# A change to a kernel

A Trainium2 kernel in Tile. Each change is traced through the code before it is run; then its result is given, and at the end why.

## The inputs

From the reference program:

~~~python
kernel_name = 'mk_flamingo_gated_d4_seqx_r4_a2a067'
~~~

The reference program's inputs, by name, type and shape:

~~~text
x: float32 [16, 128, 256]
ctx_1024: float32 [16, 128, 256]
fside_Bx1xSxS2_0: float32 [16, 1, 128, 128]
mask_BxSxS2_bk0: bool [16, 128, 128]
mask_BxS2_bk0: bool [16, 128]
g_xattn: float32 [4]
g_ffn: float32 [4]
L0_xattn_Wq: float32 [256, 256]
L0_xattn_bq: float32 [256]
L0_xattn_Wk: float32 [256, 256]
L0_xattn_bk: float32 [256]
L0_xattn_Wv: float32 [256, 256]
L0_xattn_bv: float32 [256]
L0_xattn_Wo: float32 [256, 256]
L0_xattn_bo: float32 [256]
L0_ffn_router_w: float32 [8, 256]
L0_ffn_gate_w: float32 [8, 704, 256]
L0_ffn_up_w: float32 [8, 704, 256]
L0_ffn_down_w: float32 [8, 256, 704]
L1_xattn_Wq: float32 [256, 256]
L1_xattn_bq: float32 [256]
L1_xattn_Wk: float32 [256, 256]
L1_xattn_bk: float32 [256]
L1_xattn_Wv: float32 [256, 256]
L1_xattn_bv: float32 [256]
L1_xattn_Wout: float32 [256, 256]
L1_xattn_bout: float32 [256]
L1_ffn_gate_w: float32 [8, 256]
L1_ffn_gate_bias: float32 [8]
L1_ffn_w1: float32 [8, 512, 256]
L1_ffn_w2: float32 [8, 256, 512]
L1_ffn_w3: float32 [8, 512, 256]
L1_ffn_sw1: float32 [512, 256]
L1_ffn_sw2: float32 [256, 512]
L1_ffn_sw3: float32 [512, 256]
L2_xattn_Wq: float32 [256, 256]
L2_xattn_bq: float32 [256]
L2_xattn_Wk: float32 [256, 256]
L2_xattn_bk: float32 [256]
L2_xattn_Wv: float32 [256, 256]
L2_xattn_bv: float32 [256]
L2_xattn_Wo: float32 [256, 256]
L2_xattn_bo: float32 [256]
L2_ffn_phi_w: float32 [2048, 256]
L2_ffn_phi_b: float32 [2048]
L2_ffn_expert_w: float32 [64, 256, 256]
L2_ffn_expert_b: float32 [64, 256]
L3_xattn_W_Q: float32 [256, 1024]
L3_xattn_W_K: float32 [256, 1024]
L3_xattn_W_V: float32 [256, 1024]
L3_xattn_W_O: float32 [1024, 256]
L3_ffn_Wq: float32 [256, 512]
L3_ffn_bq: float32 [512]
L3_ffn_bn_gamma: float32 [64]
L3_ffn_bn_beta: float32 [64]
L3_ffn_sub_key0: float32 [32, 32]
L3_ffn_sub_key1: float32 [32, 32]
L3_ffn_expert_down: float32 [256, 256]
L3_ffn_expert_up: float32 [256, 256]
~~~

## The kernel

This version passes the check below. Parts that the changes do not touch are left out, as marked.

~~~python
from contextlib import ExitStack
import numpy as np
import concourse.bacc as bacc
import concourse.bass as bass
import concourse.tile as tile
from concourse import mybir
from concourse._compat import with_exitstack
from concourse.bass_utils import run_bass_kernel_spmd
from concourse.masks import make_identity
F32 = mybir.dt.float32
I32 = mybir.dt.int32
BF16 = mybir.dt.bfloat16
AF = mybir.ActivationFunctionType
ALU = mybir.AluOpType
AX = mybir.AxisListType
P = 128
B, S, D = 16, 128, 256
NH = 16
NG, GT = 4, 512
# ... lines 20 to 22 left out
WSLOT = 4352
NBLK0 = B * S // P + 7
NBLK1 = 2 * B * S // P + 7
@with_exitstack
def flamingo_gated(ctx: ExitStack, tc: tile.TileContext, a, out):
# ... lines 28 to 34 stand in the diff
    psum = ctx.enter_context(tc.tile_pool(name="psum", bufs=8, space=bass.MemoryType.PSUM))
    def bank(name):
# ... lines 37 to 47 stand in the diff
    nc.scalar.activation(gates, gates, AF.Tanh)
    def gate_x(layer):
        return gates[:, layer : layer + 1]
    def gate_f(layer):
        return gates[:, 4 + layer : 5 + layer]
    ident = const.tile([P, P], F32, name="ident")
# ... lines 54 to 58 left out
    before = const.tile([P, P], F32, name="before")
# ... lines 60 to 64 left out
        nc.gpsimd.iota(i, pattern=[[step, n]], base=0, channel_multiplier=0)
# ... lines 66 to 70 left out
    tiles = counting(2 * B, P, "tiles")
    parti = const.tile([P, 1], I32, name="parti")
    nc.gpsimd.iota(parti, pattern=[[0, 1]], base=0, channel_multiplier=1)
    part = const.tile([P, 1], F32, name="part")
# ... lines 75 to 77 left out
    parity = const.tile([P, 2], F32, name="parity")
# ... lines 79 to 83 left out
    nc.gpsimd.iota(sparei, pattern=[[P, NBLK1]], base=2 * B * S + 1, channel_multiplier=1)
# ... lines 85 to 88 left out
    results = [tc.dram_tile([(2 * B + n) * S, D], F32, name=f"results{i}") for i, n in enumerate((NBLK0, NBLK1))]
    def load_slot(src, cols, name, queue=nc.sync):
        t = wp.tile([P, WSLOT], F32, tag="w", name=name)
        queue.dma_start(out=t[:, 0:cols], in_=src)
# ... lines 93 to 106 stand in the diff
    ctxT = {}
    def load_context(g):
        t = ctxp.tile([P, 2, GT], F32, tag="ctxT", name="ctxT")
# ... lines 110 to 115 stand in the diff
        nc.gpsimd.tensor_scalar(ve, src, eps, 1.0, ALU.add, ALU.mult)
        nc.gpsimd.tensor_tensor(dst, ve, nhalf.to_broadcast([P, n]), ALU.pow)
    def mean_rstd(src, eps=1e-5):
        st = small.tile([P, 6], F32, tag="st", name="st")
        nc.vector.bn_stats(out=st, in_=src)
        mv = small.tile([P, 2], F32, tag="mv", name="mv")
# ... lines 122 to 133 left out
    def layernorm_T(b, dst, keep=None):
        xn = keep
        if xn is None:
            xn = row.tile([P, D], F32, tag="xn", name="xn")
        layernorm(b, xn)
        transposed(xn, dst)
    def add_gated(b, ps, gate):
        nc.vector.scalar_tensor_tensor(xb[b], ps, gate, xb[b], ALU.mult, ALU.add)
    def pipeline(n, *stages):
        for t in range(n + len(stages) - 1):
# ... lines 144 to 296 stand in the diff
                nc.gpsimd.memset(v[:, :, :, 16:32], 0.0)
                vbuf.append(v)
            kTs, qTs, xnTs, probs, outs = {}, {}, {}, {}, {}
            def keys(b):
                g = b // G
                at = b * S % GT
                if at == 0:
                    load_context((b * S // GT + 1) % NG)
                cT = ctxT[b * S // GT][:, :, at : at + gt]
                kT = gp.tile([P, 2, 2, gt], F32, tag="kT", name="kT")
                pk = bank("pk")
# ... lines 308 to 314 stand in the diff
                    for i in range(2):
                        nc.scalar.activation(
                            kT[:, c, i, :], pk[:, c * gt : (c + 1) * gt], AF.Identity,
                            bias=bk[:, i, c : c + 1], scale=parity[:, i : i + 1],
                        )
                kTs[g] = kT
                pv = bank("pv")
# ... lines 322 to 327 left out
                for i in range(G):
                    nc.vector.tensor_tensor(
                        vbuf[g % 2][:, i].rearrange("p h (s d) -> p h s d", d=16)[:, :, 0:3:2, :],
                        pv[:, i * D : (i + 1) * D].rearrange("p (h s d) -> p h s d", s=2, d=16),
                        w["bv"].rearrange("p (h s d) -> p h s d", s=2, d=16), ALU.add,
                    )
            def queries(g):
                qT = gp.tile([P, 2, gt], F32, tag="qT", name="qT")
                pq = bank("pq")
# ... lines 337 to 343 stand in the diff
                    nc.scalar.activation(
# ... lines 345 to 354 stand in the diff
                if half == 0:
                    probs[b] = [None] * 4
                slot = (2 * half, 2 * half + 1)
                banks = {j: bank(f"sc{j}") for j in slot}
# ... lines 359 to 365 left out
                for j in slot:
                    sc = banks[j].rearrange("p (c k) -> p c k", c=4)
                    e = ap.tile([P, 4, S], F32, tag="e", name="e", bufs=8)
                    if bias is not None:
                        nc.vector.tensor_tensor(e, sc, added[b][0].unsqueeze(1).to_broadcast([P, 4, S]), ALU.add)
                        sc = e
                    mx = small.tile([P, 4], F32, tag="mx", name="mx")
# ... lines 373 to 376 left out
            def normalise(b):
                for e in probs[b]:
                    rec = small.tile([P, 4], F32, tag="rec", name="rec")
                    nc.vector.tensor_reduce(rec, e, AX.X, ALU.add)
                    nc.vector.reciprocal(rec, rec)
                    if bias is not None:
                        nc.vector.tensor_scalar(rec, rec, added[b][1], None, ALU.mult)
                    nc.gpsimd.tensor_tensor(e, e, rec.unsqueeze(2).to_broadcast([P, 4, S]), ALU.mult)
            def turn(b, half):
                for j in (2 * half, 2 * half + 1):
                    e = probs[b][j]
                    pe = bank("pe")
                    for c in range(4):
                        nc.tensor.transpose(pe[:, c * P : (c + 1) * P], e[:, c, :], ident)
                    eT = ap.tile([P, 4, S], F32, tag="eT", name="eT", bufs=6)
                    nc.scalar.copy(eT, pe.rearrange("p (c q) -> p c q", c=4))
                    probs[b][j] = eT
# ... lines 394 to 405 left out
                oT = ap.tile([P, 2, S], F32, tag="oT", name="oT")
                nc.scalar.copy(oT, av[:, 0:256].rearrange("p (c t) -> p c t", c=2))
                outs[b] = oT
            def output(b):
                oT = outs.pop(b)
                po = bank("po")
                for k in range(2):
                    nc.tensor.matmul(po[:, 0:D], lhsT=oT[:, k, :], rhs=wo[:, k, :], start=(k == 0), stop=(k == 1))
                add_gated(b, po[:, 0:D], gate_x(layer))
                nc.gpsimd.tensor_tensor(xb[b], xb[b], tgbo, ALU.add)
# ... lines 416 to 439 left out
        xnT = {}
        def norm(b):
            g, i = divmod(b, 4)
            if i == 0:
                xnT[g] = xtp.tile([P, 2, GT], F32, tag="xnT", name="xnT")
            layernorm_T(b, xnT[g][:, :, i * S : (i + 1) * S], keep[b] if keep is not None else None)
# ... lines 446 to 453 left out
    class Routing:
# ... lines 455 to 479 left out
        def fill(self, pool, nblk, cum):
# ... lines 481 to 512 left out
            at = pool.tile([P, n, B], F32, name="at")
# ... lines 514 to 547 left out
            tok = pool.tile([P, nblk], I32, name="tok")
# ... lines 549 to 556 left out
            nc.vector.tensor_tensor(
                past, end[:, 8:16].unsqueeze(1).to_broadcast([P, nblk, 8]),
                count[:, 0:nblk].unsqueeze(2).to_broadcast([P, nblk, 8]), ALU.is_le,
            )
            expert = pool.tile([P, nblk], F32, name="expert")
            nc.vector.tensor_reduce(expert, past, AX.X, ALU.add)
# ... lines 563 to 569 stand in the diff
        table = src.rearrange("e p c -> (e p) c")
        cuts = [(i0, min(256, inter - i0)) for i0 in range(0, inter, 256)]
        with ExitStack() as es:
            mp = es.enter_context(tc.tile_pool(name=f"moe{layer}", bufs=2))
            weights, tokens, hidden, hiddenT = {}, {}, {}, {}
            def fetch(out, of, rows, j):
                nc.gpsimd.indirect_dma_start(
                    out=out, out_offset=None, in_=of,
                    in_offset=bass.IndirectOffsetOnAxis(ap=rows[:, j : j + 1], axis=0),
                )
# ... lines 580 to 600 left out
                sg = mp.tile([P, 256], F32, tag="sg", name="sg", bufs=3)
# ... lines 602 to 605 left out
                hT = mp.tile([P, nic, P], F32, tag="hT", name="hT")
# ... lines 607 to 619 left out
            def down(j):
                wd = weights.pop(j)[:, 4 * inter : width].rearrange("p (c d) -> p c d", c=nic)
                hT = hiddenT.pop(j)
                pd = bank("pd")
# ... lines 624 to 630 left out
                i = nc.gpsimd.indirect_dma_start(
                    out=results[layer], in_=y, in_offset=None,
                    out_offset=bass.IndirectOffsetOnAxis(ap=routing.target[:, j : j + 1], axis=0),
                )
                tc.declare_no_dep(i.ins, group=f"results{layer}", reason="each row of results is written once")
                tc.add_to_no_dep_group(f"results{layer}", i.ins)
# ... lines 637 to 642 stand in the diff
                    turn_hidden(t - 1)
                if 0 <= t + 1 < nblk:
                    turn_tokens(t + 1)
                if 0 <= t < nblk:
                    for cut in cuts[1:]:
# ... lines 648 to 666 stand in the diff
            for e in range(n_exp):
                t = load_slot(src[e], 4 * inter + nic * D, f"we{layer}_{e}")
                wg = t[:, 0 : 2 * inter].rearrange("p (c i) -> p c i", c=2)
                wu = t[:, 2 * inter : 4 * inter].rearrange("p (c i) -> p c i", c=2)
                wd = t[:, 4 * inter : 4 * inter + nic * D].rearrange("p (c d) -> p c d", c=nic)
                for g in range(NG):
                    hT = mp.tile([P, nic, GT], F32, tag="hT", name="hT")
                    for ic in range(nic):
                        m = min(P, inter - ic * P)
                        cols = slice(ic * P, ic * P + m)
                        pg = bank("pg")
                        pu = bank("pu")
                        for k in range(2):
                            nc.tensor.matmul(pg[0:m, :], lhsT=wg[:, k, cols], rhs=xnT[g][:, k, :], start=(k == 0), stop=(k == 1))
                        for k in range(2):
                            nc.tensor.matmul(pu[0:m, :], lhsT=wu[:, k, cols], rhs=xnT[g][:, k, :], start=(k == 0), stop=(k == 1))
                        sg = mp.tile([P, GT], F32, tag="sg", name="sg", bufs=3)
                        nc.scalar.activation(sg[0:m, :], pg[0:m, :], AF.Silu)
                        nc.vector.tensor_tensor(hT[0:m, ic, :], sg[0:m, :], pu[0:m, :], ALU.mult)
                    for i in range(4):
                        b = 4 * g + i
                        pd = bank("pd")
                        for ic in range(nic):
                            m = min(P, inter - ic * P)
                            nc.tensor.matmul(
                                pd[:, 0:D], lhsT=hT[0:m, ic, i * S : (i + 1) * S], rhs=wd[0:m, ic, :],
                                start=(ic == 0), stop=(ic == nic - 1),
                            )
                        add_gated(b, pd[:, 0:D], weight(b, e))
    def attention_ffn0():
        with tc.tile_pool(name="r0", bufs=1) as rp:
            wr = rp.tile([P, 2, 8], F32, name="wr0")
            nc.sync.dma_start(out=wr, in_=a["rw0"])
            routing = Routing(0, rp, 1, NBLK0, wr)
            vals = [rp.tile([P, 16], F32, tag=f"lg{i}", name=f"lg{i}") for i in range(2)]
            for t in vals:
                nc.gpsimd.memset(t, SENT)
            def route(b):
                xn = row.tile([P, D], F32, tag="xn", name="xn")
                xT = rp.tile([P, 2, P], F32, tag="rT", name="rT", bufs=2)
                layernorm_T(b, xT, xn)
                nc.sync.dma_start(out=normed[0][b * S : (b + 1) * S, :], in_=xn)
                nc.vector.tensor_copy(vals[b % 2][:, 0:8], routing.logits(b, xT))
                routing.choose(b, vals[b % 2])
# ... lines 711 to 718 stand in the diff
            gb = rp.tile([P, 8], F32, name="gb1")
            nc.sync.dma_start(out=gb, in_=broadcast(a["gb1"], 8))
            routing = Routing(1, rp, 2, NBLK1, wr)
# ... lines 722 to 728 stand in the diff
                if i == 0:
                    xnT[g] = xtp.tile([P, 2, GT], F32, tag="xnT", name="xnT")
                xn = row.tile([P, D], F32, tag="xn", name="xn")
                xT = xnT[g][:, :, i * S : (i + 1) * S]
                layernorm_T(b, xT, xn)
# ... lines 734 to 743 left out
                nc.vector.tensor_scalar(lg, lg, tot, None, ALU.mult)
                nc.vector.tensor_tensor(vals[b % 2][:, 0:8], lg, gb, ALU.add)
                routing.choose(b, vals[b % 2])
                nc.vector.tensor_scalar(lg, lg, gate_f(1), None, ALU.mult)
                for t, m in zip(weights, routing.masks):
# ... lines 749 to 766 stand in the diff
            phi = load_slot(a["phi"], 4096, "phi")[:, 0:4096].rearrange("p (c n) -> p c n", c=2)
            yt = [yp.tile([P, 2, D], F32, tag=f"yt{c}", name=f"yt{c}") for c in range(8)]
            top = yp.tile([P, B, 2, 32], F32, name="top")
# ... lines 770 to 826 left out
            def fetch(n):
                cw = wp.tile([P, WSLOT], F32, tag="w", name="cw")[:, 0:4096].rearrange("p (i m) -> p i m", i=2)
                nc.sync.dma_start(out=cw, in_=spill[2 * n : 2 * n + 2].rearrange("i p m -> p i m"))
                for i in range(2):
                    cws[2 * n + i] = cw[:, i, :]
# ... lines 832 to 886 left out
            with tc.tile_pool(name="comb", bufs=3) as cp:
# ... lines 888 to 901 left out
                def turn(u):
                    b, q = divmod(u, 4)
                    pt = bank("pt")
                    for c in range(4):
                        nc.tensor.transpose(
                            pt[:, c * P : (c + 1) * P], cws[b][:, (4 * q + c) * P : (4 * q + c + 1) * P], ident
                        )
                    cTs[u] = cp.tile([P, 4, S], F32, tag="cT", name="cT", bufs=5)
                    nc.scalar.copy(cTs[u], pt.rearrange("p (c t) -> p c t", c=4))
# ... lines 911 to 936 left out
    def attention_ffn3():
        norm, xnT = norm_stage()
        attention3(after=[norm])
        with ExitStack() as es:
            kp = es.enter_context(tc.tile_pool(name="pk", bufs=1))
            pp = es.enter_context(tc.tile_pool(name="pw", bufs=2))
# ... lines 943 to 961 left out
            half = kp.tile([P, 1], F32, name="half")
            nc.gpsimd.memset(half, 0.5)
            def inv_norm(dst, sumsq, n):
                nc.gpsimd.tensor_tensor(dst, sumsq, half.to_broadcast([P, n]), ALU.pow)
                nc.vector.tensor_scalar(dst, dst, 1e-12, None, ALU.max)
                nc.vector.reciprocal(dst, dst)
# ... lines 968 to 1005 left out
                t = kp.tile([P, D], F32, tag=f"eh{b}", name="eh")
# ... lines 1007 to 1032 left out
            def score(b):
                q = qT[b // 4][:, :, (b % 4) * S : (b % 4 + 1) * S]
                both = ctxp.tile([P, 2, 4, S], F32, tag="ctxT", name="both")
                q2, qn = both[:, 0], both[:, 1]
                nc.scalar.activation(q2, q, AF.Square, bias=shift, scale=gain)
                nc.scalar.activation(qn, q, AF.Identity, bias=shift, scale=gain)
                pn = bank("pn")
                for c in range(4):
# ... lines 1041 to 1047 stand in the diff
                sc = scored[b % 3]
                nc.scalar.copy(sc[:, :, 0:32], ps.rearrange("p (g k) -> p g k", k=32))
# ... lines 1050 to 1056 stand in the diff
                for h in range(16):
                    nc.vector.max(out=best[:, h, :], in_=sc[:, h, :])
                nc.vector.memset(best[:, :, 4:8], SENT)
                rep = pp.tile([P, 16, 36], F32, tag="rep", name="rep", bufs=1)
# ... lines 1061 to 1068 left out
                wv = w.rearrange("p (h s) k -> p h s k", s=2)
# ... lines 1070 to 1077 left out
                rest = pp.tile([P, 1], F32, tag="rest", name="rest", bufs=3)
# ... lines 1079 to 1084 left out
                picked[b] = pr, rest
            def mix(b):
                pr, rest = picked.pop(b)
                we = bank("we")
                for h in range(8):
# ... lines 1090 to 1100 stand in the diff
                transposed(mixed.pop(b), eT)
                po = bank("po")
                for k in range(2):
                    nc.tensor.matmul(po[:, 0:D], lhsT=eT[:, k, :], rhs=wu[:, k, :], start=(k == 0), stop=(k == 1))
                add_gated(b, po[:, 0:D], gate_f(3))
                nc.sync.dma_start(out=out[b], in_=xb[b])
            for t in range(B + 4):
                if 2 <= t < B + 2:
                    pick(t - 2)
                if t < B:
                    score(t)
                if 3 <= t < B + 3:
# ... lines 1113 to 1119 stand in the diff
                m = rp.tile([P, S], a["mask"].dtype, tag="m", name="m")
                nc.sync.dma_start(out=m, in_=a["mask"][b])
                r = rp.tile([P, S], F32, tag="r", name="r")
                nc.sync.dma_start(out=r, in_=a["rel"][b])
                mf = rp.tile([P, S], F32, tag="mf", name="mf")
                nc.vector.tensor_scalar(mf, m, -1.0, HUGE, ALU.add, ALU.mult)
                f = rp.tile([P, 1], F32, tag="f", name="f")
                nc.vector.tensor_reduce(f, mf, AX.X, ALU.max)
# ... lines 1128 to 1134 stand in the diff
        with tc.tile_pool(name="kpm", bufs=1) as rp:
            m = rp.tile([P, B, S], a["mask_k"].dtype, name="mk")
            nc.sync.dma_start(out=m, in_=a["mask_k"].unsqueeze(0).to_broadcast([P, B, S]))
# ... lines 1138 to 1158 stand in the diff
def _head_slots(w):
    o = np.zeros((*w.shape[:-1], NH, 32), w.dtype)
    o[..., 0:16] = w.reshape(*w.shape[:-1], NH, 16)
    return o.reshape(*w.shape[:-1], NH * 32)
def _attention(wq, bq, wk, bk, wv, wo):
# ... lines 1164 to 1170 left out
def _experts(gate, up, down):
    inter = gate.shape[1]
    nic = -(-inter // P)
# ... lines 1174 to 1180 left out
    shared = [np.concatenate([i[f"L1_ffn_{w}"], i[f"L1_ffn_s{w}"][None]]) for w in ("w1", "w3", "w2")]
# ... lines 1182 to 1185 left out
        ctxT=i["ctx_1024"].reshape(B * S, 2, P).transpose(2, 1, 0),
# ... lines 1187 to 1199 left out
        we1=_experts(*shared),
# ... lines 1201 to 1234 left out
~~~

## The check

Each version is built for the chip and then run in the instruction-level simulator with its race detector on. The run must end, and the outputs must be finite and agree with the reference within bounds. A version can fail by a data race, a semaphore race, a deadlock, NaN or inf, wrong values, a read of memory that it has not written, or a refusal by the build. The simulator fills memory that was never written with NaN and refuses most reads of bytes that still belong to an earlier tile. Tile gives a tile its slot at its first write; tiles of one tag take their slots in the order in which the code first writes them, while other ready work may be reordered; a deadlock over slots is found when the kernel is built.

## Change 1, to the kernel above

~~~diff
--- before.py
+++ after.py
@@ -28,7 +28,7 @@
     nc = tc.nc
     const = ctx.enter_context(tc.tile_pool(name="const", bufs=1))
     resid = ctx.enter_context(tc.tile_pool(name="resid", bufs=1))
-    xtp = ctx.enter_context(tc.tile_pool(name="xtp", bufs=5))
+    xtp = ctx.enter_context(tc.tile_pool(name="xtp", bufs=4))
     wp = ctx.enter_context(tc.tile_pool(name="wp", bufs=4))
     small = ctx.enter_context(tc.tile_pool(name="small", bufs=6))
     row = ctx.enter_context(tc.tile_pool(name="row", bufs=3))
@@ -37,11 +37,11 @@
         return psum.tile([P, 512], F32, tag="ps", name=name)
     def broadcast(ap, n):
         return ap.rearrange("(o n) -> o n", o=1).to_broadcast([P, n])
-    xb = []
-    for b in range(B):
-        t = resid.tile([P, D], F32, tag=f"x{b}", name=f"x{b}")
-        nc.sync.dma_start(out=t, in_=a["x"][b])
-        xb.append(t)
+    xb = [resid.tile([P, D], F32, tag=f"x{b}", name=f"x{b}") for b in range(B)]
+    def load_x(b):
+        nc.sync.dma_start(out=xb[b], in_=a["x"][b])
+    for b in range(2):
+        load_x(b)
     gates = const.tile([P, 8], F32, name="gates")
     nc.sync.dma_start(out=gates[:, 0:4], in_=broadcast(a["g_xattn"], 4))
     nc.sync.dma_start(out=gates[:, 4:8], in_=broadcast(a["g_ffn"], 4))
@@ -93,14 +93,36 @@
         return t
     aw = {}
     def load_attention(layer):
-        t = load_slot(a[f"aw{layer}"], 3592, f"aw{layer}")
+        t = wp.tile([P, WSLOT], F32, tag="w", name=f"aw{layer}")
+        src = a[f"aw{layer}"]
+        nc.sync.dma_start(out=t[:, 0:2560], in_=src[:, 0:2560])
         nc.sync.dma_start(out=t[:, 3592:3848], in_=broadcast(a[f"bv{layer}"], D))
         nc.sync.dma_start(out=t[:, 3848:4104], in_=broadcast(a[f"bo{layer}"], D))
+        wo = t[:, 2560:3072].rearrange("p (c m) -> p c m", c=2)
+        bqk = t[:, 3328:3332].rearrange("p (n c) -> p n c", n=2)
+        for i in range(2):
+            for j in range(4):
+                r = slice(64 * i + 16 * j, 64 * i + 16 * (j + 1))
+                part = src[32 * j : 32 * j + 16, :]
+                nc.sync.dma_start(
+                    out=bqk[r], in_=part[:, 3584:3592].rearrange("p (n c i) -> p n c i", n=2, c=2)[:, :, :, i]
+                )
+                nc.sync.dma_start(
+                    out=wo[r], in_=part[:, 2560:3584].rearrange("p (c i m) -> p c i m", c=2, i=2)[:, :, i, :]
+                )
+        bq = t[:, 3332:3334]
+        nc.vector.tensor_scalar(bq, bqk[:, 0, :], 0.25, None, ALU.mult)
+        bk = t[:, 3336:3340].rearrange("p (i c) -> p i c", i=2)
+        for i in range(2):
+            nc.vector.tensor_scalar(bk[:, i, :], bqk[:, 1, :], parity[:, i : i + 1], None, ALU.mult)
+        tgbo = t[:, 3072:3328]
+        nc.vector.tensor_scalar(tgbo, t[:, 3848:4104], gate_x(layer), None, ALU.mult)
+        wq, wk = (
+            t[:, n * 1024 : (n + 1) * 1024].rearrange("p (k h s) -> p k h s", k=2, s=32)[:, :, :, 0:16] for n in range(2)
+        )
         aw[layer] = dict(
-            slots=t,
-            wv=t[:, 2048:2560].rearrange("p (c m) -> p c m", c=2),
-            bv=t[:, 3592:3848],
-            bo=t[:, 3848:4104],
+            wq=wq, wk=wk, wv=t[:, 2048:2560].rearrange("p (c m) -> p c m", c=2), wo=wo,
+            bq=bq, bk=bk, bv=t[:, 3592:3848], tgbo=tgbo,
         )
     load_attention(0)
     ctxp = ctx.enter_context(tc.tile_pool(name="ctxp", bufs=2))
@@ -110,6 +132,8 @@
         nc.sync.dma_start(out=t, in_=a["ctxT"][:, :, g * GT : (g + 1) * GT])
         ctxT[g] = t
     load_context(0)
+    for b in range(2, B):
+        load_x(b)
     def rsqrt(dst, src, eps):
         n = src.shape[-1]
         ve = small.tile([P, n], F32, tag=f"ve{n}", name="ve")
@@ -144,153 +168,142 @@
             for k, stage in enumerate(stages):
                 if 0 <= t - k < n:
                     stage(t - k)
-    def xattn(layer, dh, weights, scale, per_group, bias=None, after=()):
-        rows = 64
-        nr = P // rows
-        nch = NH // nr
-        hv = min(NH, 512 // dh)
-        gt = per_group * S
-        wq, wk, wv, wo = (weights[k] for k in ("wq", "wk", "wv", "wo"))
+    def xattn64(layer, wqk, wvo, bias, after=()):
+        G = 2
+        gt = G * S
+        wq, wk = (wqk[:, n * 2048 : (n + 1) * 2048].rearrange("p (c m) -> p c m", c=2) for n in range(2))
+        wv = wvo[:, 0:2048].rearrange("p (c m) -> p c m", c=2)
+        wo = wvo[:, 2048:4096].rearrange("p (c m) -> p c m", c=8)
         with ExitStack() as es:
             gp = es.enter_context(tc.tile_pool(name=f"qkv{layer}", bufs=2))
             ap = es.enter_context(tc.tile_pool(name=f"att{layer}", bufs=2))
-            vbuf = []
-            for n in range(2):
-                v = gp.tile([P, per_group, NH, rows], F32, tag=f"v{n}", name="v", bufs=1)
-                vbuf.append(v)
-            groups, probs, outs = {}, {}, {}
-            def project(dst, w, src, c):
-                pj = bank("pj")
+            kTs, qTs, vs, xnTs, probs, oTs = {}, {}, {}, {}, {}, {}
+            def keys(g, c):
+                if c == 0:
+                    if g + 1 < NG:
+                        load_context(g + 1)
+                    kTs[g] = wp.tile([P, WSLOT], F32, tag="w", name="kT")[:, 0:4096].rearrange("p (c t) -> p c t", c=8)
+                pk = bank("pk")
                 for k in range(2):
                     nc.tensor.matmul(
-                        pj[:, 0:gt], lhsT=w[:, k, c * P : (c + 1) * P], rhs=src[:, k, 0:gt],
+                        pk, lhsT=wk[:, k, c * P : (c + 1) * P], rhs=ctxT[g][:, k, :], start=(k == 0), stop=(k == 1)
+                    )
+                nc.scalar.copy(kTs[g][:, c, :], pk)
+            def queries(g, c):
+                if c == 0:
+                    qTs[g] = gp.tile([P, 8, gt], F32, tag="qT", name="qT")
+                pq = bank("pq")
+                for i in range(2):
+                    for k in range(2):
+                        nc.tensor.matmul(
+                            pq[:, i * gt : (i + 1) * gt], lhsT=wq[:, k, (c + i) * P : (c + i + 1) * P],
+                            rhs=xnTs[g][:, k, :], start=(k == 0), stop=(k == 1),
+                        )
+                nc.scalar.copy(qTs[g][:, c : c + 2, :], pq.rearrange("p (c t) -> p c t", c=2))
+            def value_rows(b, n):
+                if n == 0:
+                    vs[b] = gp.tile([P, NH * 64], F32, tag="v", name="v", bufs=3)
+                pv = bank("pv")
+                for k in range(2):
+                    nc.tensor.matmul(
+                        pv, lhsT=ctxT[b // 4][:, k, b % 4 * S : (b % 4 + 1) * S], rhs=wv[:, k, n * 512 : (n + 1) * 512],
                         start=(k == 0), stop=(k == 1),
                     )
-                nc.scalar.copy(dst, pj[:, 0:gt])
-            def prepare(b):
-                if b % per_group:
-                    return
-                at = b * S % GT
-                if at == 0:
-                    load_context((b * S // GT + 1) % NG)
-                cT = ctxT[b * S // GT][:, :, at : at + gt]
-                kT = gp.tile([P, nch, gt], F32, tag="kT", name="kT")
-                for c in range(nch):
-                    project(kT[:, c, :], wk, cT, c)
-                v = vbuf[b // per_group % 2]
-                w = hv * dh
-                for i in range(per_group):
-                    for n in range(NH // hv):
-                        pv = bank("pv")
-                        for k in range(2):
-                            nc.tensor.matmul(
-                                pv[:, 0:w], lhsT=cT[:, k, i * S : (i + 1) * S], rhs=wv[:, k, n * w : (n + 1) * w],
-                                start=(k == 0), stop=(k == 1),
-                            )
-                        dst = v[:, i, n * hv : (n + 1) * hv, 0:dh]
-                        pvv = pv[:, 0:w].rearrange("p (h d) -> p h d", d=dh)
-                        nc.vector.tensor_copy(dst, pvv)
-                xnT = xtp.tile([P, 2, GT], F32, tag="xnT", name="xnT")
-                for i in range(per_group):
-                    layernorm_T(b + i, xnT[:, :, i * S : (i + 1) * S])
-                qT = gp.tile([P, nch, gt], F32, tag="qT", name="qT")
-                for c in range(nch):
-                    project(qT[:, c, :], wq, xnT, c)
-                groups[b // per_group] = (qT, kT, v)
-            def scores(b):
-                qT, kT, _ = groups[b // per_group]
-                tok = slice(b % per_group * S, (b % per_group + 1) * S)
-                add, factor = bias(b) if bias is not None else (None, None)
-                tiles = []
-                for c0 in range(0, nch, 4):
-                    banks = [bank(f"sc{j}") for j in range(nr)]
+                nc.vector.tensor_copy(vs[b][:, n * 512 : (n + 1) * 512], pv)
+            def norm(b):
+                if b % G == 0:
+                    xnTs[b // G] = gp.tile([P, 2, gt], F32, tag="xqT", name="xqT")
+                layernorm_T(b, xnTs[b // G][:, :, b % G * S : (b % G + 1) * S])
+            def scores(b, half):
+                if half == 0:
+                    probs[b] = bias(b), {}
+                qT = qTs[b // G][:, :, b % G * S : (b % G + 1) * S]
+                kT = kTs[b // 4][:, :, b % 4 * S : (b % 4 + 1) * S]
+                banks = [bank(f"sc{j}") for j in range(2)]
+                for c in range(4):
+                    for j in range(2):
+                        r = slice(64 * j, 64 * (j + 1))
+                        nc.tensor.matmul(
+                            banks[j][:, c * P : (c + 1) * P], lhsT=qT[r, 4 * half + c, :], rhs=kT[r, 4 * half + c, :],
+                            start=True, stop=True,
+                        )
+                add, tiles = probs[b]
+                for j in range(2):
+                    e = ap.tile([P, 4, S], F32, tag="e", name="e", bufs=8)
+                    nc.vector.tensor_tensor(
+                        e, banks[j].rearrange("p (c k) -> p c k", c=4), add.unsqueeze(1).to_broadcast([P, 4, S]), ALU.add
+                    )
+                    mx = small.tile([P, 4], F32, tag="mx", name="mx")
+                    nc.vector.tensor_reduce(mx, e, AX.X, ALU.max)
+                    nc.vector.tensor_tensor(e, e, mx.unsqueeze(2).to_broadcast([P, 4, S]), ALU.subtract)
+                    nc.scalar.activation(e, e, AF.Exp, scale=0.125)
+                    tiles[half, j] = e
+            def normalise(b):
+                for e in probs[b][1].values():
+                    rec = small.tile([P, 4], F32, tag="rec", name="rec")
+                    nc.vector.tensor_reduce(rec, e, AX.X, ALU.add)
+                    nc.vector.reciprocal(rec, rec)
+                    nc.gpsimd.tensor_tensor(e, e, rec.unsqueeze(2).to_broadcast([P, 4, S]), ALU.mult)
+            def turn(b, half):
+                tiles = probs[b][1]
+                for j in range(2):
+                    e = tiles[half, j]
+                    pe = bank("pe")
                     for c in range(4):
-                        for j in range(nr):
-                            r = slice(rows * j, rows * j + dh)
-                            nc.tensor.matmul(
-                                banks[j][:, c * P : (c + 1) * P], lhsT=qT[r, c0 + c, tok], rhs=kT[r, c0 + c, tok],
-                                start=True, stop=True,
-                            )
-                    for j in range(nr):
-                        sc = banks[j].rearrange("p (c k) -> p c k", c=4)
-                        e = ap.tile([P, 4, S], F32, tag="e", name="e", bufs=7)
-                        if add is not None:
-                            nc.vector.tensor_tensor(e, sc, add.unsqueeze(1).to_broadcast([P, 4, S]), ALU.add)
-                            sc = e
-                        mx = small.tile([P, 4], F32, tag="mx", name="mx")
-                        nc.vector.tensor_reduce(mx, sc, AX.X, ALU.max)
-                        nc.vector.tensor_tensor(e, sc, mx.unsqueeze(2).to_broadcast([P, 4, S]), ALU.subtract)
-                        nc.scalar.activation(e, e, AF.Exp, scale=scale)
-                        rec = small.tile([P, 4], F32, tag="rec", name="rec")
-                        nc.vector.tensor_reduce(rec, e, AX.X, ALU.add)
-                        nc.vector.reciprocal(rec, rec)
-                        if factor is not None:
-                            nc.vector.tensor_scalar(rec, rec, factor, None, ALU.mult)
-                        nc.gpsimd.tensor_tensor(e, e, rec.unsqueeze(2).to_broadcast([P, 4, S]), ALU.mult)
-                        tiles.append((c0, j, e))
-                probs[b] = tiles
-            def values(b):
-                v = groups[b // per_group][2]
-                tiles = probs.pop(b)
-                oT = ap.tile([P, nch, S], F32, tag="oT", name="oT")
-                for c0 in range(0, nch, 4):
-                    av = bank("av")
-                    for t0, j, e in tiles:
-                        if t0 != c0:
-                            continue
-                        pe = bank("pe")
-                        for c in range(4):
-                            nc.tensor.transpose(pe[:, c * P : (c + 1) * P], e[:, c, :], ident)
-                        eT = ap.tile([P, 4, S], F32, tag="eT", name="eT", bufs=3)
-                        nc.scalar.copy(eT, pe.rearrange("p (c q) -> p c q", c=4))
-                        for c in range(4):
-                            nc.tensor.matmul(
-                                av[rows * j : rows * (j + 1), c * P : (c + 1) * P],
-                                lhsT=v[:, b % per_group, nr * (c0 + c) + j, :], rhs=eT[:, c, :],
-                                start=True, stop=True,
-                            )
-                    nc.scalar.copy(oT[:, c0 : c0 + 4, :], av.rearrange("p (c t) -> p c t", c=4))
-                outs[b] = oT
+                        nc.tensor.transpose(pe[:, c * P : (c + 1) * P], e[:, c, :], ident)
+                    eT = ap.tile([P, 4, S], F32, tag="eT", name="eT", bufs=6)
+                    nc.scalar.copy(eT, pe.rearrange("p (c q) -> p c q", c=4))
+                    tiles[half, j] = eT
+            def values(b, half):
+                if half == 0:
+                    oTs[b] = ap.tile([P, 8, S], F32, tag="oT", name="oT")
+                tiles = probs[b][1]
+                av = bank("av")
+                for c in range(4):
+                    for j in range(2):
+                        h = 2 * (4 * half + c) + j
+                        nc.tensor.matmul(
+                            av[64 * j : 64 * (j + 1), c * P : (c + 1) * P], lhsT=vs[b][:, 64 * h : 64 * (h + 1)],
+                            rhs=tiles[half, j][:, c, :], start=True, stop=True,
+                        )
+                nc.scalar.copy(oTs[b][:, 4 * half : 4 * half + 4, :], av.rearrange("p (c t) -> p c t", c=4))
             def output(b):
-                oT = outs.pop(b)
+                oT = oTs.pop(b)
                 po = bank("po")
-                for k in range(nch):
-                    nc.tensor.matmul(po[:, 0:D], lhsT=oT[:, k, :], rhs=wo[:, k, :], start=(k == 0), stop=(k == nch - 1))
+                for k in range(8):
+                    nc.tensor.matmul(po[:, 0:D], lhsT=oT[:, k, :], rhs=wo[:, k, :], start=(k == 0), stop=(k == 7))
                 add_gated(b, po[:, 0:D], gate_x(layer))
-            pipeline(B, prepare, scores, values, output, *after)
-    def xattn16(layer, bias=None, after=()):
-        w, slots = aw[layer], aw[layer]["slots"]
+            for t in range(B + 7 + len(after)):
+                for half in range(2):
+                    if 0 <= t - 4 < B:
+                        scores(t - 4, half)
+                    if 0 <= t - 5 < B:
+                        turn(t - 5, half)
+                    if 0 <= t < B:
+                        keys(t // 4, t % 4 * 2 + half)
+                    if 0 <= t - 2 < B:
+                        queries(t // 2 - 1, t % 2 * 4 + half * 2)
+                    if 0 <= t - 3 < B:
+                        value_rows(t - 3, half)
+                    if half == 0 and t < B:
+                        norm(t)
+                    if 0 <= t - 5 < B:
+                        values(t - 5, half)
+                if 0 <= t - 4 < B:
+                    normalise(t - 4)
+                if 0 <= t - 6 < B:
+                    output(t - 6)
+                for k, stage in enumerate(after):
+                    if 0 <= t - 7 - k < B:
+                        stage(t - 7 - k)
+    def xattn16(layer, bias=None, after=(), joining=None):
+        w = aw[layer]
         G = 2
         gt = G * S
         with ExitStack() as es:
             gp = es.enter_context(tc.tile_pool(name=f"qkv{layer}", bufs=2))
             ap = es.enter_context(tc.tile_pool(name=f"att{layer}", bufs=2))
-            pw = gp.tile([P, 2, 2, D], F32, name="pw", bufs=1)
-            for n in range(2):
-                nc.gpsimd.tensor_copy(
-                    pw[:, n].rearrange("p c (h d) -> p c h d", d=16),
-                    slots[:, n * 1024 : (n + 1) * 1024].rearrange("p (c h s) -> p c h s", c=2, s=32)[:, :, :, 0:16],
-                )
-            wq, wk = pw[:, 0], pw[:, 1]
-            wo = gp.tile([P, 2, D], F32, name="wo", bufs=1)
-            bqk = gp.tile([P, 2, 2], F32, name="bqk", bufs=1)
-            for i in range(2):
-                for j in range(4):
-                    r = slice(64 * i + 16 * j, 64 * i + 16 * (j + 1))
-                    src = a[f"aw{layer}"][32 * j : 32 * j + 16, :]
-                    nc.sync.dma_start(
-                        out=wo[r], in_=src[:, 2560:3584].rearrange("p (c i m) -> p c i m", c=2, i=2)[:, :, i, :]
-                    )
-                    nc.sync.dma_start(
-                        out=bqk[r], in_=src[:, 3584:3592].rearrange("p (n c i) -> p n c i", n=2, c=2)[:, :, :, i]
-                    )
-            tgbo = gp.tile([P, D], F32, name="tgbo", bufs=1)
-            nc.vector.tensor_scalar(tgbo, w["bo"], gate_x(layer), None, ALU.mult)
-            bq = gp.tile([P, 2], F32, name="bq", bufs=1)
-            nc.vector.tensor_scalar(bq, bqk[:, 0, :], 0.25, None, ALU.mult)
-            bk = gp.tile([P, 2, 2], F32, name="bk", bufs=1)
-            for i in range(2):
-                nc.vector.tensor_scalar(bk[:, i, :], bqk[:, 1, :], parity[:, i : i + 1], None, ALU.mult)
+            wq, wk, wo, bq, bk, tgbo = (w[k] for k in ("wq", "wk", "wo", "bq", "bk", "tgbo"))
             vbuf = []
             for n in range(2):
                 v = gp.tile([P, G, 8, 48], F32, tag=f"v{n}", name="v", bufs=1)
@@ -308,7 +321,7 @@
                 for c in range(2):
                     for k in range(2):
                         nc.tensor.matmul(
-                            pk[:, c * gt : (c + 1) * gt], lhsT=wk[:, k, c * P : (c + 1) * P], rhs=cT[:, k, :],
+                            pk[:, c * gt : (c + 1) * gt], lhsT=wk[:, k, 8 * c : 8 * c + 8, :], rhs=cT[:, k, :],
                             start=(k == 0), stop=(k == 1),
                         )
                 for c in range(2):
@@ -337,7 +350,7 @@
                 for c in range(2):
                     for k in range(2):
                         nc.tensor.matmul(
-                            pq[:, c * gt : (c + 1) * gt], lhsT=wq[:, k, c * P : (c + 1) * P], rhs=xnTs[g][:, k, :],
+                            pq[:, c * gt : (c + 1) * gt], lhsT=wq[:, k, 8 * c : 8 * c + 8, :], rhs=xnTs[g][:, k, :],
                             start=(k == 0), stop=(k == 1),
                         )
                 for c in range(2):
@@ -345,10 +358,27 @@
                         qT[:, c, :], pq[:, c * gt : (c + 1) * gt], AF.Identity, bias=bq[:, c : c + 1], scale=0.25
                     )
                 qTs[g] = qT
+            joined = {}
+            def fetch(b):
+                src, picks, _ = joining
+                joined[b] = []
+                for i in range(picks):
+                    y = gp.tile([P, D], F32, tag=f"got{i}", name=f"got{i}", bufs=4)
+                    r0 = (i * B + b) * S
+                    nc.sync.dma_start(out=y, in_=src[r0 : r0 + S, :])
+                    joined[b].append(y)
             def norm(b):
+                if joining is not None:
+                    if b + 3 < B:
+                        fetch(b + 3)
+                    for i, y in enumerate(joined.pop(b)):
+                        add_gated(b, y, joining[2](i, b))
                 if b % G == 0:
                     xnTs[b // G] = gp.tile([P, 2, gt], F32, tag="xqT", name="xqT")
                 layernorm_T(b, xnTs[b // G][:, :, b % G * S : (b % G + 1) * S])
+            if joining is not None:
+                for b in range(3):
+                    fetch(b)
             def scores(b, half):
                 qT, kT = qTs[b // G], kTs[b // G]
                 tok = slice(b % G * S, (b % G + 1) * S)
@@ -563,7 +593,7 @@
             nc.vector.tensor_scalar(expert, expert, 7.0, float(P), ALU.min, ALU.mult)
             self.rows = self.pool.tile([P, nblk], I32, name="rows")
             nc.vector.tensor_scalar(self.rows, expert, part, None, ALU.add)
-    def sorted_experts(routing, src, inter):
+    def sorted_experts(routing, src, inter, lead=None):
         layer, nblk = routing.layer, routing.nblk
         nic = (inter + P - 1) // P
         width = 4 * inter + nic * D
@@ -637,6 +667,8 @@
             for t in range(-3, nblk + 1):
                 if 0 <= t + 3 < nblk:
                     load(t + 3)
+                if t == 0 and lead is not None:
+                    lead()
                 if 0 <= t < nblk:
                     gate_up(t, cuts[0])
                 if 0 <= t - 1 < nblk:
@@ -648,19 +680,6 @@
                         gate_up(t, cut)
                 if 0 <= t - 1 < nblk:
                     down(t - 1)
-    def add_results(routing, pool, weight):
-        for g in range(NG):
-            got = []
-            for i in range(len(routing.masks)):
-                y = pool.tile([P, 4, D], F32, tag=f"got{i}", name=f"got{i}", bufs=2)
-                r0 = (i * B + 4 * g) * S
-                nc.sync.dma_start(
-                    out=y, in_=results[routing.layer][r0 : r0 + GT, :].rearrange("(b p) d -> p b d", p=P)
-                )
-                got.append(y)
-            for j in range(4):
-                for i, y in enumerate(got):
-                    add_gated(4 * g + j, y[:, j, :], weight(i, 4 * g + j))
     def experts(layer, src, n_exp, inter, xnT, weight):
         nic = (inter + P - 1) // P
         with tc.tile_pool(name=f"moe{layer}", bufs=2) as mp:
@@ -711,8 +730,8 @@
             attention0(after=[route])
             routing.solve()
             sorted_experts(routing, a["we0"], 704)
-            add_results(routing, rp, lambda i, b: gate_f(0))
-    def attention_ffn1():
+        return results[0], 1, lambda i, b: gate_f(0)
+    def attention_ffn1(joining):
         with tc.tile_pool(name="r1", bufs=1) as rp:
             wr = rp.tile([P, 2, 8], F32, name="wr1")
             nc.sync.dma_start(out=wr, in_=a["rw1"])
@@ -722,7 +741,7 @@
             vals = [rp.tile([P, 16], F32, tag=f"lg{i}", name=f"lg{i}") for i in range(2)]
             for t in vals:
                 nc.gpsimd.memset(t, SENT)
-            weights = [rp.tile([P, B], F32, tag=f"wt{i}", name=f"wt{i}") for i in range(2)]
+            weights = [const.tile([P, B], F32, tag=f"wt{i}", name=f"wt{i}") for i in range(2)]
             xnT = {}
             def route(b):
                 g, i = divmod(b, 4)
@@ -749,18 +768,19 @@
                     own = small.tile([P, 8], F32, tag="own1", name="own")
                     nc.vector.tensor_tensor(own, lg, m[:, b, :], ALU.mult)
                     nc.vector.tensor_reduce(t[:, b : b + 1], own, AX.X, ALU.add)
-            attention1(after=[route])
-            experts(1, a["we1"][8:9], 1, 512, [xnT[g] for g in range(NG)], lambda b, e: gate_f(1))
+            attention1([route], joining)
             routing.solve()
-            sorted_experts(routing, a["we1"][0:8], 512)
-            add_results(routing, rp, lambda i, b: weights[i][:, b : b + 1])
-    def attention_ffn2():
+            def shared():
+                experts("s", a["we1"][8:9], 1, 512, [xnT[g] for g in range(NG)], lambda b, e: gate_f(1))
+            sorted_experts(routing, a["we1"][0:8], 512, shared)
+        return results[1], 2, lambda i, b: weights[i][:, b : b + 1]
+    def attention_ffn2(joining):
         with ExitStack() as es:
             kept = es.enter_context(ExitStack())
             kp = kept.enter_context(tc.tile_pool(name="keep", bufs=1))
             keep = [kp.tile([P, D], F32, tag=f"k{b}", name=f"k{b}") for b in range(B)]
             norm, xnT = norm_stage(keep)
-            attention2(after=[norm])
+            attention2([norm], joining)
             yp = es.enter_context(tc.tile_pool(name="soft", bufs=1))
             pb = yp.tile([P, 2048], F32, name="phib")
             nc.sync.dma_start(out=pb, in_=broadcast(a["phib"], 2048))
@@ -1041,7 +1061,8 @@
                     nc.tensor.matmul(pn[:, c * 4 : (c + 1) * 4], lhsT=q2[:, c, :], rhs=blk, start=True, stop=True)
                 rn = pp.tile([P, 16], F32, tag="rn", name="rn", bufs=3)
                 nc.vector.tensor_copy(rn, pn[:, 0:16])
-                inv_norm(rn, rn, 16)
+                nc.gpsimd.tensor_tensor(rn, rn, half.to_broadcast([P, 16]), ALU.pow)
+                nc.gpsimd.tensor_scalar(rn, rn, 1e-12, 1.0, ALU.max, ALU.mult)
                 ps = bank("ps")
                 for c in range(4):
                     nc.tensor.matmul(ps[:, c * P : (c + 1) * P], lhsT=qn[:, c, :], rhs=kdT, start=True, stop=True)
@@ -1050,7 +1071,8 @@
                 raw[b], norms[b] = sc, rn
             def pick(b):
                 rn, sc = norms.pop(b), raw.pop(b)
-                w = pp.tile([P, 16, 32], F32, tag="wgt", name="wgt")
+                nc.vector.reciprocal(rn, rn)
+                w = pp.tile([P, 16, 32], F32, tag="wgt", name="wgt", bufs=3)
                 for h in range(16):
                     nc.scalar.activation(w[:, h, :], sc[:, h, 0:32], AF.Exp, scale=rn[:, h : h + 1])
                 best = pp.tile([P, 16, 8], F32, tag="best", name="best")
@@ -1090,11 +1112,10 @@
                     nc.tensor.matmul(
                         we[:, 0:D], lhsT=ident, rhs=pr[:, h].rearrange("p i k -> p (i k)"), start=(h == 0), stop=(h == 7)
                     )
+                    if h == 0:
+                        nc.tensor.matmul(we[:, D - 1 : D], lhsT=ident, rhs=rest, start=False, stop=False)
                 ew = pp.tile([P, D], F32, tag="ew", name="ew")
                 nc.vector.tensor_tensor(ew, eh[b], we[:, 0:D], ALU.mult)
-                nc.vector.scalar_tensor_tensor(
-                    ew[:, D - 1 : D], eh[b][:, D - 1 : D], rest, ew[:, D - 1 : D], ALU.mult, ALU.add
-                )
                 mixed[b] = ew
             def apply(b):
                 eT = pp.tile([P, 2, P], F32, tag="eT", name="eT")
@@ -1113,7 +1134,7 @@
                     mix(t - 3)
                 if t >= 4:
                     apply(t - 4)
-    def attention1(after):
+    def attention1(after, joining):
         load_attention(1)
         with tc.tile_pool(name="rel", bufs=3) as rp:
             def bias(b):
@@ -1128,7 +1149,7 @@
                 nc.vector.tensor_scalar(f, f, -1.0, None, ALU.is_ge)
                 nc.vector.scalar_tensor_tensor(r, r, 0.25, mf, ALU.mult, ALU.add)
                 return r, f
-            xattn16(1, bias, after)
+            xattn16(1, bias, after, joining)
     def attention3(after):
         wa = load_slot(a["wqk3"], 4096, "wqk3", nc.gpsimd)
         wb = load_slot(a["wvo3"], 4096, "wvo3", nc.gpsimd)
@@ -1138,21 +1159,15 @@
             def bias(b):
                 mf = rp.tile([P, S], F32, tag="mf", name="mf", bufs=2)
                 nc.vector.tensor_scalar(mf, m[:, b, :], -HUGE, None, ALU.mult)
-                return mf, None
-            weights = dict(
-                wq=wa[:, 0:2048].rearrange("p (c m) -> p c m", c=2),
-                wk=wa[:, 2048:4096].rearrange("p (c m) -> p c m", c=2),
-                wv=wb[:, 0:2048].rearrange("p (c m) -> p c m", c=2),
-                wo=wb[:, 2048:4096].rearrange("p (c m) -> p c m", c=8),
-            )
-            xattn(3, 64, weights, 0.125, 2, bias, after)
+                return mf
+            xattn64(3, wa, wb, bias, after)
     def attention0(after):
         xattn16(0, after=after)
-    def attention2(after):
+    def attention2(after, joining):
         load_attention(2)
-        xattn16(2, after=after)
-    for block in (attention_ffn0, attention_ffn1, attention_ffn2, attention_ffn3):
-        block()
+        xattn16(2, after=after, joining=joining)
+    attention_ffn2(attention_ffn1(attention_ffn0()))
+    attention_ffn3()
 def _rows(w, c):
     n = w.shape[-1]
     return w.reshape(*w.shape[:-2], c, P, n).swapaxes(-3, -2).reshape(*w.shape[:-2], P, c * n)
~~~

### Trace

**Step 1. Hunks, in order.**
- `xtp` goes from 5 to 4 buffers.
- `xb` tiles are created at once. `load_x` runs for 0 and 1 early and for 2..15 after `load_context(0)`.
- `load_attention` writes columns of one "w" slot: weights, `wo`, `bqk`, `bq`, `bk`, `tgbo`.
- `xattn` becomes `xattn64`, with kT in "w" slots and new tags `xqT` and `v`.
- `xattn16` drops `pw`. Its lhsT becomes `wk[:, k, 8 * c : 8 * c + 8, :]`.
- `joining` adds `got{i}` tiles, 4 buffers, filled from `results`.
- `sorted_experts` gains `lead`, called at t == 0. `add_results` goes away.
- In block 1, `weights` move to `const`, and the shared expert runs as `lead` under the name "s".
- In block 3, `rn` is clamped on GpSimd and inverted in `pick`; `wgt` has 3 buffers; `rest` is added by a matmul.
- The block calls are chained.

**Step 2. xtp.** Printed users of tag `xnT` are the four groups of a block. The fifth holder was the temporary in the old `xattn`, which is deleted; `xattn64` uses `xqT` in its own pool. Whether left-out lines of block 3 draw on `xtp` is not visible.

**Step 3. load_attention columns.** The ranges are 0:2560, wo 2560:3072, tgbo 3072:3328, bqk 3328:3332, bq 3332:3334, bk 3336:3340, bv 3592:3848 and bo 3848:4104. They are disjoint and inside 4352. The rows `64 * i + 16 * j` with i 0..1 and j 0..3 cover 0..127, so all of `wo` and `bqk` is written. `parity` and the tanh of `gates` are both written above the first call. The numbers equal those of the old separate tiles.

**Step 4. Strided lhsT.** `wk[:, k, 8c:8c+8, :]` is 8 runs of 16 with a step of 32, giving 128 columns. Partitions come from dim 0 and later dims step inside the row, as the Trainium skill's SBUF page asks. The selected elements are those `pw` used to copy. No printed line makes the shape illegal.

**Step 5. xattn64 by hand.** kT[0] is written at t = 0..3, and `scores` reads it at t = 4..7; kT[1] is written at 4..7 and kT[2] from t = 8. With wa and wb that fills exactly four "w" slots.

For contexts, load(2) is issued at t = 4, and `value_rows(1..3)` read context 0 at t = 4..6. The load waits for them, its first reader is `keys(2, 0)` at t = 8, and nothing at t = 4..6 needs it. No cycle results.

qT[0] is filled at t = 2, 3 and read at t = 4, 5; qT[2] starts at t = 6. v[0] is written at t = 3 and read at t = 5; v[3] starts at t = 6, which three buffers cover. `xqT` of group 0 is read at t = 2, 3, and group 2 starts at t = 4. The two row tiles in `scores` write separate banks, as the PSUM page requires. The last `after` runs at t = 22, inside range(24) with one stage.

**Step 6. joining.** `fetch(0..2)` runs first, then `norm(b)` fetches b + 3 before popping b. That makes four live, against `bufs=4`. Rows `(i * B + b) * S` match the old `(i * B + 4 * g) * S` plus `j * S` rows. `weights` live in `const`, so they outlast `r1`; `gate_f` does too. `layernorm_T` follows `add_gated` on the same `xb[b]`, so the value is complete.

**Step 7. Block 3 arithmetic.** The max with 1e-12 then mult by 1.0 is the old clamp; the reciprocal follows in `pick` before the Exp reads `rn`. `rn` with 3 buffers covers t..t+2, since `pick(t - 2)` precedes `score(t)`. For `rest`, the h == 0 matmul with start=True overwrites columns 0:256 and sets their bits. The one-column matmul then adds, and h = 1..7 add. The product eh * (we + rest) equals the old sum.

**Step 8. lead and the "w" slots.** The loop is:
`for t in range(-3, nblk + 1): ... load(t + 3)`, then `if t == 0 and lead is not None: lead()`, then `gate_up(t, cuts[0])`.

At t = -3, -2, -1, 0 come load(0), load(1), load(2), load(3). The body of `load` is left out. `down` reads `weights.pop(j)[:, 4 * inter : width]`. For layer 0 the width is 2816 + 1536 = 4352, exactly WSLOT. For layer 1 it is 2048 + 1024 = 3072, and the upper bound `width` is still needed, so the tile is wider than the data. The printed lines therefore point to a `wp` tile of tag "w". That pool has `bufs=4`.

Are all four slots held when `lead` begins? aw1 is done after attention 1. Blocks 0..3 take four slots. weights[0] is last read by `down(0)`, issued at t = 1.

**Step 9. What lead needs.** `experts("s", ...)` starts with `load_slot(src[e], ...)`, a fifth "w" tile. Its DMA can claim a slot only after `down(0)`. Then `pg = bank("pg")` is first written by a matmul reading `wg`, a view of that fifth tile.

Can `gate_up(0)` and `down(0)` overtake it? There is no data dependency, so ordinary reordering would allow it. Their outputs, however, are PSUM tiles: `bank` always uses `tag="ps"`, and `pd = bank("pd")` in `down` is printed. Tiles of one tag are first written in code order, and `lead` writes its first "ps" tile before `pd` of `down(0)`. So `down(0)` waits for the shared `pg`, which waits for the shared weights, which wait for a slot, which waits for `down(0)`. That is a cycle.

**Step 10. Could something break it?** The eight banks do not help, since the order is by tag rather than by count. In the previous code load(4) at t = 1 also waited for `down(0)`, but no "ps" writer before `down(0)` read it, so it only stalled a DMA. The shared expert formerly ran before `routing.solve()`, with slots free. A call before the fourth load would have found a slot, but here `load(t + 3)` stands above `lead()`.

**Step 11. Weighing.** The remaining hunks close. The slot cycle in block 1 would hold on every schedule, provided `load` takes its weights from tag "w", which the slice and WSLOT suggest but the printed lines do not show outright. The forecast is a deadlock over slots, found when the kernel is built.

Verdict before the run: it deadlocks (chance of passing: 24 in 100).

### Result

The version was refused by the build.

~~~text
AssertionError: matmul: the stationary operand (lhsT) lowers to [[4352, 128], [32, 8], [1, 16]], which must be a [K, M] pattern with exactly one free dimension (got 3 dims including the partition dim); slice or rearrange lhsT so its free dims merge (the compiler back end: "RHS AP can only have one free dimension")
  line 730, in attention_ffn0: attention0(after=[route])
  line 1165, in attention0: xattn16(0, after=after)
  line 458, in xattn16: keys(t - G)
  line 323, in keys: nc.tensor.matmul(
~~~

## Trying a fix

The message refuses the lhsT of the `pk` matmul in `keys`. Its pattern `[[4352, 128], [32, 8], [1, 16]]` has the row pitch 4352 of the "w" slot over 128 partitions, then 8 heads at a step of 32 and 16 columns each. Sixteen columns do not reach the next head, so the two free dims cannot merge, and one is allowed. Step 4 counted these runs and took them as legal. The change dropped `pw`, which packed the heads, and sliced `wk[:, k, 8 * c : 8 * c + 8, :]` instead; `wq` in `queries` has the same slip. A repair has to give the lhsT one free dim, as packed columns do. The DMA in `load_attention` can drop the padding on arrival: 64 heads of 16 fill 0:1024, 512 columns per matrix. That needs no extra tile, whereas a restored `pw` would.

~~~diff
--- before.py
+++ after.py
@@ -96,5 +96,9 @@
         t = wp.tile([P, WSLOT], F32, tag="w", name=f"aw{layer}")
         src = a[f"aw{layer}"]
-        nc.sync.dma_start(out=t[:, 0:2560], in_=src[:, 0:2560])
+        nc.sync.dma_start(
+            out=t[:, 0:1024].rearrange("p (m s) -> p m s", s=16),
+            in_=src[:, 0:2048].rearrange("p (m s) -> p m s", s=32)[:, :, 0:16],
+        )
+        nc.sync.dma_start(out=t[:, 2048:2560], in_=src[:, 2048:2560])
         nc.sync.dma_start(out=t[:, 3592:3848], in_=broadcast(a[f"bv{layer}"], D))
         nc.sync.dma_start(out=t[:, 3848:4104], in_=broadcast(a[f"bo{layer}"], D))
@@ -119,5 +123,5 @@
         nc.vector.tensor_scalar(tgbo, t[:, 3848:4104], gate_x(layer), None, ALU.mult)
         wq, wk = (
-            t[:, n * 1024 : (n + 1) * 1024].rearrange("p (k h s) -> p k h s", k=2, s=32)[:, :, :, 0:16] for n in range(2)
+            t[:, n * 512 : (n + 1) * 512].rearrange("p (k m) -> p k m", k=2) for n in range(2)
         )
         aw[layer] = dict(
@@ -322,5 +326,5 @@
                     for k in range(2):
                         nc.tensor.matmul(
-                            pk[:, c * gt : (c + 1) * gt], lhsT=wk[:, k, 8 * c : 8 * c + 8, :], rhs=cT[:, k, :],
+                            pk[:, c * gt : (c + 1) * gt], lhsT=wk[:, k, c * P : (c + 1) * P], rhs=cT[:, k, :],
                             start=(k == 0), stop=(k == 1),
                         )
@@ -351,5 +355,5 @@
                     for k in range(2):
                         nc.tensor.matmul(
-                            pq[:, c * gt : (c + 1) * gt], lhsT=wq[:, k, 8 * c : 8 * c + 8, :], rhs=xnTs[g][:, k, :],
+                            pq[:, c * gt : (c + 1) * gt], lhsT=wq[:, k, c * P : (c + 1) * P], rhs=xnTs[g][:, k, :],
                             start=(k == 0), stop=(k == 1),
                         )
~~~

Each lhsT becomes 128 adjacent columns, one free dim, in the order k, head, element that `pw` had. The DMA gives each partition 64 runs of 16 on both sides, and columns 1024:2048 stay unread, so no space is added. The main risk is the fault that this refusal hid: `lead()` after `load(3)` likely asks for a fifth "w" slot, as steps 8 to 10 argue, and the build would then report a deadlock. That rests on left-out lines of `load` and weighs heavily. Chance of passing: 27 in 100.

The patched version deadlocked.

~~~text
DeadlockException: Deadlock detected!
Tile ctxT_10360 (needed by I-10361, InstDMACopy from kernel.py::136) is waiting for a slot of tag 'ctxT' (without tag= or offset=, a tile's tag is its name) of pool 'ctxp' (bufs=2); all of that tag's slots are held by ctxT_6563, ctxT_9875.
Tile wes_0_7879 (needed by I-7880, InstDMACopy from kernel.py::92) is waiting for a slot of tag 'w' of pool 'wp' (bufs=4); all of that tag's slots are held by we1_7839, we1_7847, we1_7855, we1_7868.
Tile xr_8148 (needed by I-8151, InstDMACopy from kernel.py::610) is waiting for a slot of tag 'xr' (without tag= or offset=, a tile's tag is its name) of pool 'moe1' (bufs=3); all of that tag's slots are held by xr_7851, xr_7859, xr_7872.
If the tiles on a line above must be live at the same time, raise bufs= for their tag or give some of them another tag.
  line 1250, in kernel: with tile.TileContext(nc) as tc:
~~~

### A second try, on top of the first

The run shows that the first fault is gone: the lhsT refusal no longer appears, and scheduling ends in the deadlock that it hid. The second line names it. `wes_0_7879`, the slot of the shared expert, waits for tag 'w', whose four slots are held by `we1_7839`, `we1_7847`, `we1_7855` and `we1_7868`. Those are loads 0 to 3, issued at t = -3 to 0 before `lead()`. Block 0 leaves only after `down(0)` at t = 1, whose "ps" tile follows those of `lead`; these need the shared weights. The cycle is that of steps 8 to 10. The `xr` line (three held) and the `ctxT` line likely show later tiles stalled behind it. The change set it off with `lead()` below `load(t + 3)`. A repair can leave a slot free; swapping these calls does, without a fifth buffer.

~~~diff
--- before.py
+++ after.py
@@ -670,8 +670,8 @@
                 tc.add_to_no_dep_group(f"results{layer}", i.ins)
             for t in range(-3, nblk + 1):
+                if t == 0 and lead is not None:
+                    lead()
                 if 0 <= t + 3 < nblk:
                     load(t + 3)
-                if t == 0 and lead is not None:
-                    lead()
                 if 0 <= t < nblk:
                     gate_up(t, cuts[0])
~~~

At t = 0 blocks 0 to 2 hold three slots, and the shared expert takes the fourth, since `aw1` is spent. Its matmuls need no data from the sorted loop. `load(3)` then waits for its last matmul, and `gate_up(3)` comes only at t = 3, so no cycle remains there. Buffer counts stay as they were. What remains open is whether block 3, with kT in the "w" slots, closes its own cycle, and whether values or races fail in the first full run. Chance of passing: 66 in 100.

The patched version passed the check.

The run confirms both patches together: the packed columns build, the swap ends the deadlock, and values and races pass, though not on a chip. It cures both faults. It gives up issuing `load(3)` ahead of the shared expert. The swap alone was not tested. The question left open about block 3 is settled by the same run: its slots close no cycle, since a deadlock over slots would have been found when the kernel was built. The first try's "64 heads of 16" are 64 runs: 16 heads for each `k` of `wq` and `wk`. Reading the held tiles as loads 0 to 3 guesses at left-out lines of `load`.

## Why change 1 failed

The build states the first rule: the stationary operand is a [K, M] pattern with exactly one free dimension. Before the change `nc.gpsimd.tensor_copy` into `pw` protected both matmuls, since a slice of 128 columns was one run.

The second rule is that a tile waits for a slot of its tag until a holder's last use, and that tiles of one tag are first written in code order. Before the change the shared expert ran ahead of `routing.solve()`, with no sorted block holding a slot.

Both are cured for the check.

On a chip. The build refuses this version, so no program exists and nothing reaches a chip.

The trace in hindsight. Step 4 reached the operand and closed it wrongly: "No printed line makes the shape illegal." It tested partitions and element selection, then took the missing rule as leave. The removed `pw` copy was the printed clue, for it existed only to make these elements dense.

Step 11 put the block 1 slot cycle first. `keys` of layer 0 is traced earlier, so the build refused there before it came to any slot. The cycle was real all the same: once the operand was packed, the build reported it, and tag 'w' of the message bears out what the slice and WSLOT had only suggested. Steps 8 to 10 hold. The verdict named a fault that was there, but not the one that this version met first.

To carry over. When a change drops a packing copy and gives a matmul a strided view as lhsT, write out its [step, count] pairs and check that the free dims merge into one, since the builder refuses the stationary operand otherwise. When a helper is called inside a prefetching loop, count the slots already held at that point, as a refusal earlier in the build can hide a deadlock.
